# A change to a kernel

A Trainium2 kernel in Tile. Each change is traced through the code before it is run; then its result is given, and at the end why.

## The inputs

The reference program's inputs, by name, type and shape:

~~~text
x: float32 [8, 256, 256]
ctx_768: float32 [8, 256, 192]
mask_BxS2_bk0: bool [8, 256]
L0_attn_wq: float32 [16, 256, 16]
L0_attn_bq: float32 [16, 1, 16]
L0_attn_wk: float32 [16, 256, 16]
L0_attn_bk: float32 [16, 1, 16]
L0_attn_wv: float32 [16, 256, 16]
L0_attn_bv: float32 [16, 1, 16]
L0_attn_wo: float32 [256, 256]
L0_attn_bo: float32 [256]
L0_xattn_Wq: float32 [256, 256]
L0_xattn_bq: float32 [256]
L0_xattn_Wk: float32 [192, 256]
L0_xattn_bk: float32 [256]
L0_xattn_Wv: float32 [192, 256]
L0_xattn_bv: float32 [256]
L0_ffn_gate_w: float32 [256, 8]
L0_ffn_Wg: float32 [8, 256, 512]
L0_ffn_Wu: float32 [8, 256, 512]
L0_ffn_Wd: float32 [8, 512, 256]
L1_attn_Wq: float32 [256, 256]
L1_attn_bq: float32 [256]
L1_attn_Wk: float32 [256, 256]
L1_attn_bk: float32 [256]
L1_attn_Wv: float32 [256, 256]
L1_attn_bv: float32 [256]
L1_attn_Wo: float32 [256, 256]
L1_attn_bo: float32 [256]
L1_xattn_ln_x_g: float32 [192]
L1_xattn_ln_x_b: float32 [192]
L1_xattn_ln_l_g: float32 [256]
L1_xattn_ln_l_b: float32 [256]
L1_xattn_qn_g: float32 [64]
L1_xattn_kn_g: float32 [64]
L1_xattn_Wq: float32 [256, 256]
L1_xattn_Wkv: float32 [512, 192]
L1_xattn_Wlkv: float32 [512, 256]
L1_xattn_Wo: float32 [256, 256]
L1_xattn_bo: float32 [256]
L1_ffn_Wr: float32 [256, 8]
L1_ffn_W1: float32 [8, 256, 1024]
L1_ffn_b1: float32 [8, 1024]
L1_ffn_W2: float32 [8, 1024, 256]
L1_ffn_b2: float32 [8, 256]
L2_attn_w_qkv: float32 [256, 768]
L2_attn_w_out: float32 [256, 256]
L2_xattn_Wq: float32 [256, 512]
L2_xattn_Wk: float32 [192, 512]
L2_xattn_Wv: float32 [192, 512]
L2_xattn_Wo: float32 [512, 256]
L2_xattn_bo: float32 [256]
L2_ffn_Ws1: float32 [256, 128]
L2_ffn_Ws2: float32 [128, 256]
L2_ffn_W1: float32 [8, 256, 128]
L2_ffn_W2: float32 [8, 128, 256]
L2_ffn_Wr: float32 [256, 8]
L3_attn_Wq: float32 [256, 1024]
L3_attn_Wk: float32 [256, 1024]
L3_attn_Wv: float32 [256, 1024]
L3_attn_Wo: float32 [1024, 256]
L3_attn_rel_emb: float32 [32, 16]
L3_xattn_Wq: float32 [256, 1024]
L3_xattn_Wk: float32 [192, 1024]
L3_xattn_Wv: float32 [192, 1024]
L3_xattn_Wo: float32 [1024, 256]
L3_xattn_bo: float32 [256]
L3_ffn_shared_w1: float32 [1024, 256]
L3_ffn_shared_w2: float32 [256, 1024]
L3_ffn_experts_w1: float32 [8, 1024, 256]
L3_ffn_experts_w2: float32 [8, 256, 1024]
L3_ffn_gate_w: float32 [8, 256]
~~~

## The kernel

This version passes the check below. Parts that the changes do not touch are left out, as marked.

~~~python
from contextlib import ExitStack, contextmanager
import numpy as np
import concourse.bass as bass
import concourse.tile as tile
from concourse.ap import dram_disjoint_views
from concourse import mybir
from concourse.masks import make_identity
from concourse._compat import with_exitstack
F32 = mybir.dt.float32
I32 = mybir.dt.int32
U8 = mybir.dt.uint8
AF = mybir.ActivationFunctionType
ALU = mybir.AluOpType
AX = mybir.AxisListType
PSUM = bass.MemoryType.PSUM
P = 128
B, S, D, C = 8, 256, 256, 192
NT = S // P
NB2 = B // 2
# ... lines 20 to 25 stand in the diff
def decoder_kernel(ctx: ExitStack, tc: tile.TileContext, t: dict, out: bass.AP, run=range(12)):
    nc = tc.nc
    const = ctx.enter_context(tc.tile_pool(name="const", bufs=1))
    xpool = ctx.enter_context(tc.tile_pool(name="xpool", bufs=1))
    xtpool = ctx.enter_context(tc.tile_pool(name="xtpool", bufs=6))
    ring = ctx.enter_context(tc.tile_pool(name="ring", bufs=6))
    small = ctx.enter_context(tc.tile_pool(name="small", bufs=4))
    rows = ctx.enter_context(tc.tile_pool(name="rows", bufs=4))
    dram = ctx.enter_context(tc.tile_pool(name="dram", bufs=1, space=bass.MemoryType.DRAM))
    ps = ctx.enter_context(tc.tile_pool(name="ps", bufs=2, space=PSUM))
    by_layer = [None, {}]
    @contextmanager
    def banks(**alias):
        with tc.tile_pool(name="psl", bufs=2, space=PSUM, reuse_waits="tile") as pool:
            by_layer[:] = [pool, alias]
            yield
    def bank(tag, name):
        tag = by_layer[1].get(tag, tag)
        pool = ps if tag in ("mm", "av") else by_layer[0]
        return pool.tile([P, 512], F32, tag=tag, name=name)
    def two_banks(name):
        return by_layer[0].tile([P, 2, 512], F32, tag="st", name=name)
    ident = const.tile([P, P], F32, tag="ident", name="ident")
    make_identity(nc, ident)
    nhalf = const.tile([P, 24], F32, tag="nhalf", name="nhalf")
    nc.gpsimd.memset(nhalf, -0.5)
    iota8 = const.tile([P, 4, E8], F32, tag="iota8", name="iota8")
    nc.gpsimd.iota(iota8, pattern=[[0, 4], [1, E8]], base=0, channel_multiplier=0,
                   allow_small_or_imprecise_dtypes=True)
    sums5 = const.tile([P, 2, B], F32, tag="sums5", name="sums5")
    iotap = const.tile([P, 1], F32, tag="iotap", name="iotap")
    nc.gpsimd.iota(iotap, pattern=[[0, 1]], base=0, channel_multiplier=1,
                   allow_small_or_imprecise_dtypes=True)
    routed = {}
    TT = B * NT
    slots = dram.tile([E8 * B * S, D], F32, tag="slots", name="slots")
    given = dram.tile([NTILES * 256, D], F32, tag="given", name="given")
    cmask = const.tile([P, P], F32, tag="cmask", name="cmask")
    nc.gpsimd.memset(cmask, 0.0)
    nc.gpsimd.affine_select(out=cmask, in_=cmask, compare_op=ALU.is_ge, fill=NEG, base=0,
                            pattern=[[-1, P]], channel_multiplier=1)
    hc = const.tile([P, 6], F32, tag="hc", name="hc")
    nc.sync.dma_start(out=hc, in_=t["strips"])
    def load_cols(name, n):
        a = const.tile([P, n], F32, tag=name, name=f"c_{name}")
        nc.sync.dma_start(out=a, in_=t[name])
# ... lines 72 to 76 left out
    xs = []
    for b in range(B):
        xb = xpool.tile([P, NT, D], F32, tag=f"x{b}", name=f"x{b}")
        nc.sync.dma_start(out=xb, in_=t["x"][b].rearrange("(t p) d -> p t d", p=P))
        xs.append(xb)
    xT = [None] * NB2
    xT_next = [None] * NB2
    def wtile(name):
        return ring.tile([P, 2048], F32, tag="w", name=name)
    def wload(dst, src):
        nc.sync.dma_start(out=dst, in_=src)
    def wpart(w, c0, k, cols, src):
        p = src.shape[0] // k
        v = w[:p, c0:c0 + k * cols].rearrange("p (k c) -> p k c", k=k)
        wload(v, src.rearrange("(k p) c -> p k c", p=p))
# ... lines 92 to 116 left out
    def evac(dst, src):
        turn[0] += 1
        if turn[0] % 3 == 0:
            nc.scalar.copy(dst, src)
        else:
            dve.tensor_copy(dst, src)
    def leave(dst, src):
        if mybir.EngineType.DVE in chains:
            nc.scalar.copy(dst, src)
        else:
            evac(dst, src)
# ... lines 128 to 139 left out
    def transpose_x(b, name):
# ... lines 141 to 144 left out
        for c in range(2):
            for q in range(NT):
                transpose(tr[:, c * S + q * P:c * S + (q + 1) * P],
                                    xs[b][:, q, c * P:(c + 1) * P], ident)
        dst, src = xT_next[p][:, :, off:off + S], tr.rearrange("p (c s) -> p c s", c=2)
        if name == "l4":
            for c in range(2):
                nc.scalar.activation(dst[:, c, :], src[:, c, :], AF.Copy,
                                     accum_out=sums5[:, c, b:b + 1])
        else:
            leave(dst, src)
    def norm_stats(b, y, name):
        return (b, y) + rstd_of([y[:, q, :] for q in range(NT)], f"{name}_{b}")
    def norm_scaled(of):
        b, y, mv, rs = of
        for q in range(NT):
            dve.tensor_scalar(xs[b][:, q, :], y[:, q, :], mv[:, q, 0:1], rs[:, q:q + 1],
# ... lines 162 to 164 left out
    def finish(b, name, last):
        if last:
            nc.sync.dma_start(out=out[b].rearrange("(t p) d -> p t d", p=P), in_=xs[b])
        else:
            transpose_x(b, name)
    def norm_and_transpose(b, y, name, last):
        norm(b, y, name)
        finish(b, name, last)
# ... lines 173 to 190 left out
    def exp_scores(wk, sc, segs, sums, s0, name):
# ... lines 192 to 200 left out
        for i, (q, lo, hi) in enumerate(segs):
            nc.scalar.activation(ex[:, lo:hi], sc[:, lo:hi], AF.Exp, bias=nm[:, i:i + 1],
                                 accum_out=sums[:, q, s0:s0 + 1])
# ... lines 204 to 211 left out
    def softmax_av(wk, sc, segs, v, vcol, d, av, acol, sums, s0, name):
        n = segs[-1][2]
        ex = exp_scores(wk, sc, segs, sums, s0, name)
# ... lines 215 to 224 left out
        at = wk.tile([P, NT, 256], F32, tag="at", name=f"at_{name}", bufs=2)
# ... lines 226 to 230 left out
    def transposed(wk, at, name, aT_bufs=6):
# ... lines 232 to 247 left out
    def add_x(wk, b, po, bo, name):
        if bo is not None:
            xb = wk.tile([P, NT, D], F32, tag="xb", name=f"xb_{name}", bufs=2)
            nc.gpsimd.tensor_tensor(xb, xs[b], bo.unsqueeze(1).to_broadcast([P, NT, D]), ALU.add)
        else:
            xb = xs[b]
# ... lines 254 to 259 left out
    def attention16(li, kind, wq, wk_, wv, wo, tabs=None, kbias=None, bv=None, bo=None, last=False):
# ... lines 261 to 264 left out
        with tc.tile_pool(name=f"wk{li}", bufs=2) as wk:
            vpads, nms = [], []
            for i in range(2):
                vp = wk.tile([P, NT, H, 32], F32, tag=f"vp{i}", name=f"vp{li}_{i}", bufs=1)
                nc.gpsimd.memset(vp, 0.0)
                vpads.append(vp)
                nm = wk.tile([P, NT, P], F32, tag=f"nm{i}", name=f"nm{li}_{i}", bufs=1)
                nc.gpsimd.memset(nm, 0.0)
                nms.append(nm)
# ... lines 274 to 280 left out
            def masked(dst, src, i):
                scale = hc[:, 4 + i % 2:5 + i % 2] if i < 2 else hc[:, i % 2:i % 2 + 1]
                if tabs is not None:
                    dve.scalar_tensor_tensor(dst, src, scale, tabs[:, i], ALU.mult, ALU.add)
                elif kbias is not None:
                    for c in range(2):
                        nc.scalar.activation(dst[:, c, :], src[:, c, :], AF.Identity, scale=scale,
                                             bias=kbias[:, 2 * i + c:2 * i + c + 1])
                elif i < 2:
                    nc.scalar.activation(dst, src, AF.Copy, scale=scale)
                else:
                    nc.scalar.activation(dst, src, AF.Identity, scale=scale, bias=hc[:, i:i + 1])
# ... lines 293 to 314 left out
            def step(i, s, first=lambda: None):
                products = []
                if i + 1 < len(blocks):
# ... lines 318 to 321 left out
                    for q in range(NT):
                        n = P if causal and q == 0 else S
                        lo = q * P if causal else q * S
                        products.append([
# ... lines 326 to 340 left out
                first()
# ... lines 342 to 379 left out
            def attend(i, e, whats):
# ... lines 381 to 384 left out
                for what in whats:
                    for k in range(2):
                        for j in range(4):
                            h, r = 8 * c + 2 * j + e, 32 * j
                            q0 = P if causal and k == 1 else 0
                            first = e == 0 and what == 0 and k == 0
                            matmul(av[r:r + 32, what * S + q0:(what + 1) * S],
                                   vp[:, k, h, :] if what == 0 else ones[:, e, :],
                                   eTs[i, e, j // 2][:, j % 2, k * S:k * S + S - q0],
                                   start=first, stop=e == 1 and what == 1 and k == 1,
# ... lines 395 to 406 left out
            with order_of_text(mybir.EngineType.PE, mybir.EngineType.DVE):
# ... lines 408 to 415 left out
                for i, (b, c) in enumerate(blocks):
# ... lines 417 to 426 left out
                    else:
                        step(i, 0)
                        if b > 0:
                            norm_scaled(ys.pop(b - 1))
# ... lines 431 to 443 left out
                    if b > 0:
                        if c == 0:
                            po = project_out_mm([aTs.pop(b - 1)], wo, f"{li}_{b - 1}")
                        else:
                            finish(b - 1, f"l{li}", last)
# ... lines 449 to 460 left out
                norm(B - 1, project_out(wk, B - 1, [aTs.pop(B - 1)], wo, bo, f"{li}_{B - 1}"), f"l{li}")
                finish(B - 1, f"l{li}", last)
# ... lines 463 to 483 left out
    def unit_transposed(wk, blocks, name, eT=None):
# ... lines 485 to 491 left out
    def attention64(li, H, wq, wk_, wv, wo, scale, kv_of, bo=None, rel=None, last=False, behind=None):
        d = 64
        NG = H // 4
        with tc.tile_pool(name=f"wk{li}", bufs=3) as wk:
            bias = rel
            def project(b, g):
                src, kv = xTb(b), kv_of(b)
                gn = f"{li}_{b}_{g}"
                pq = proj_T(wq, src, g * 256, f"pq_{gn}")
# ... lines 501 to 533 left out
            def turn_over(n):
                ex = exs.pop(n)
                eTs[n] = unit_transposed(wk, [ex[:, 2 * i + q, k * P:(k + 1) * P] for i in range(2)
                                              for k in range(2) for q in range(NT)],
                                         "_".join(map(str, (li,) + units[n])))
            def attend(n):
# ... lines 540 to 543 left out
                av, eT = avs[b, g], eTs.pop(n)
# ... lines 545 to 550 left out
                if c == 1:
                    aT = wk.tile([P, 2, S], F32, tag="aT", name=f"aT_{li}_{b}_{g}", bufs=5)
                    evac(aT, av.rearrange("p (c s) -> p c s", c=2))
                    aTs.setdefault(b, []).append(aT)
                    if g == NG - 1:
                        y = project_out(wk, b, aTs.pop(b), wo, bo, f"{li}_{b}")
                        norm_and_transpose(b, y, f"l{li}", last)
                        if behind is not None:
                            behind(b)
# ... lines 560 to 569 left out
    def top2(L, n, name):
        vals, hots, ids = [], [], []
        cur = L
        for i in range(2):
# ... lines 574 to 583 left out
            vals.append(v)
            hots.append(hot)
            ids.append(ix)
# ... lines 587 to 611 left out
    def top2_gates(p, wr, gates, name, trunc):
        n = 2 * NT
        L = token_logits(xT[p], wr, name)
        vals, hots, _ = top2(L, n, name)
        probs = softmax2(vals, n, name)
        if trunc:
            cut = []
            for i, pr in enumerate(probs):
                c = small.tile([P, n], F32, tag=f"cut{i}", name=f"cut{i}_{name}")
                nc.vector.tensor_scalar(c, pr, 1.0, None, ALU.is_ge)
                cut.append(c)
# ... lines 623 to 631 left out
    def add_expert(p, h, nf, w2, gates, e, name):
        for half in range(2):
            b = 2 * p + half
            py = bank("av", f"py_{name}_{half}")
            for q in range(NT):
                i = half * NT + q
                for f in range(nf):
                    nc.tensor.matmul(py[:, q * D:(q + 1) * D], h[:, f, i * P:(i + 1) * P],
                                     w2[:, f, :], start=(f == 0), stop=(f == nf - 1))
            if gates is None:
                nc.vector.tensor_tensor(xs[b], py.rearrange("p (q d) -> p q d", q=NT), xs[b],
                                        ALU.add)
            else:
                for q in range(NT):
                    nc.vector.scalar_tensor_tensor(
                        xs[b][:, q, :], py[:, q * D:(q + 1) * D],
                        gates[:, half * NT + q, e:e + 1], xs[b][:, q, :], ALU.mult, ALU.add)
    def hidden(p, w1, f, tag, name):
        ph = bank(tag, name)
        for c in range(2):
            nc.tensor.matmul(ph, w1[:, c, f * P:(f + 1) * P], xT[p][:, c, :],
                             start=(c == 0), stop=(c == 1))
        return ph
    def weights16(name, ws):
        w = wtile(name)
        return [wpart(w, 512 * i, 2, 256, src) for i, src in enumerate(ws)]
    def add_biases16(w, table, name):
        tabs = w.rearrange("p (a c s) -> p a c s", a=4, c=2)
        wload(tabs, t[table])
        for i, n in enumerate(("bq", "bk")):
            col = load_cols(f"{name}_{n}", 2)
            for e in range(2):
                part = small.tile([P, 2], F32, tag="bm", name=f"bm_{name}_{n}{e}")
                j = e if n == "bk" else 4 + e
                nc.gpsimd.tensor_tensor(part, col, hc[:, j:j + 1].to_broadcast([P, 2]), ALU.mult)
                for c in range(2):
                    nc.gpsimd.tensor_scalar(tabs[:, 2 * i + e, c, :], tabs[:, 2 * i + e, c, :],
                                            part[:, c:c + 1], None, ALU.add)
        return tabs
    def l0_attn(last):
        wq, wk_, wv, wo = weights16("w0a", [t[f"L0_attn_{n}"] for n in ("wq", "wk", "wv", "wo")])
        kbias = const.tile([P, 4, 2], F32, tag="kb0", name="kb0")
        for i, n in enumerate(("bq", "bk")):
            col = load_cols(f"L0_attn_{n}", 2)
            for e in range(2):
                j = e if n == "bk" else 4 + e
                nc.gpsimd.tensor_tensor(kbias[:, 2 * i + e, :], col,
                                        hc[:, j:j + 1].to_broadcast([P, 2]), ALU.mult)
                if n == "bk":
                    nc.gpsimd.tensor_tensor(kbias[:, 2 + e, :], kbias[:, 2 + e, :],
                                            hc[:, 2 + e:3 + e].to_broadcast([P, 2]), ALU.add)
        attention16(0, "bias", wq, wk_, wv, wo, kbias=kbias.rearrange("p i c -> p (i c)"),
                    bv=load_row("L0_attn_bv", D), bo=load_row("L0_attn_bo", D), last=last)
    def clear_slots():
        routed["clear"] = True
        zero = wtile("zero")
        nc.gpsimd.memset(zero, 0.0)
        n = E8 * B * S // 16
        for i in range(16):
            nc.sync.dma_start(out=slots[i * n:(i + 1) * n].rearrange("(p r) d -> p (r d)", p=P), in_=zero)
    def l0_xattn(last):
        w = wtile("w0x")
        wq = wpart(w, 0, 2, 256, t["L0_xattn_Wq"])
        wk_ = wpart(w, 512, 2, 256, t["L0_xattn_Wk"])
        wv = wpart(w, 1024, 2, 256, t["L0_xattn_Wv"])
        bq, bk = load_cols("L0_xattn_bq", 2), load_cols("L0_xattn_bk", 2)
        bqs = const.tile([P, 2], F32, tag="bqs1", name="bqs1")
        nc.gpsimd.tensor_scalar(bqs, bq, 1.0 / 16.0, None, ALU.mult)
        bv = load_row("L0_xattn_bv", D)
        clear_slots()
        with tc.tile_pool(name="wk1", bufs=3) as wk:
            for b in range(B):
                nm = f"1_{b}"
                kv = ctxTb(b)
                pq = proj_T(wq, xTb(b), 0, f"pq_{nm}")
                qg = wk.tile([P, 2, S], F32, tag="qg", name=f"qg_{nm}")
                for c in range(2):
                    nc.scalar.activation(qg[:, c, :], pq[:, c * S:(c + 1) * S], AF.Identity,
                                         bias=bqs[:, c:c + 1], scale=1.0 / 16.0)
                pk = proj_T(wk_, kv, 0, f"pk_{nm}")
                kg = wk.tile([P, 2, S], F32, tag="kg", name=f"kg_{nm}")
                for c in range(2):
                    nc.vector.tensor_scalar(kg[:, c, :], pk[:, c * S:(c + 1) * S], bk[:, c:c + 1],
                                            None, ALU.add)
                pv = proj_tok(wv, kv, 0, f"pv_{nm}")
                vg = wk.tile([P, NT, D], F32, tag="vg", name=f"vg_{nm}")
                nc.vector.tensor_tensor(vg, pv.rearrange("p (q d) -> p q d", q=NT),
                                        bv.unsqueeze(1).to_broadcast([P, NT, D]), ALU.add)
                sc = bank("sc", f"sc_{nm}")
                for q in range(NT):
                    for c in range(2):
                        nc.tensor.matmul(sc[:, q * S:(q + 1) * S], qg[:, c, q * P:(q + 1) * P],
                                         kg[:, c, :], start=(c == 0), stop=(c == 1))
                av = bank("av", f"av_{nm}")
                sums = small.tile([P, NT, 1], F32, tag="sums", name=f"sums_{nm}")
                softmax_av(wk, sc, ALL_KEYS, vg, 0, D, av, 0, sums, 0, nm)
                rc = small.tile([P, NT, 1], F32, tag="rc", name=f"rc_{nm}")
                nc.vector.reciprocal(rc, sums)
                y = wk.tile([P, NT, D], F32, tag="y", name=f"y_{nm}", bufs=2)
                for q in range(NT):
                    nc.vector.scalar_tensor_tensor(y[:, q, :], av[:, q * D:(q + 1) * D], rc[:, q, :],
                                                   xs[b][:, q, :], ALU.mult, ALU.add)
                norm_and_transpose(b, y, "l1", last)
    def l0_ffn(last):
        NF = 4
        wr = load_router("L0_ffn_gate_w")
        with tc.tile_pool(name="wk2", bufs=2) as wk:
            gates = []
            for p in range(NB2):
# ... lines 741 to 753 left out
                gates.append(g)
            for e in range(E8):
                wa, wb = wtile(f"w2a_{e}"), wtile(f"w2b_{e}")
# ... lines 757 to 759 left out
                for p in range(NB2):
# ... lines 761 to 768 left out
                    if e == E8 - 1:
                        for half in range(2):
                            norm_and_transpose(2 * p + half, xs[2 * p + half], "l2", last)
    def l1_attn(last):
        wq, wk_, wv, wo = weights16("w3a", [t[f"L1_attn_{n}"] for n in ("Wq", "Wk", "Wv", "Wo")])
        tabs = add_biases16(wtile("w3t"), "alibi", "L1_attn")
        attention16(3, "alibi", wq, wk_, wv, wo, tabs=tabs, bv=load_row("L1_attn_bv", D),
                    bo=load_row("L1_attn_bo", D), last=last)
    def l1_xattn(last):
        H, d = 4, 64
        wa, wb = wtile("w4a"), wtile("w4b")
# ... lines 780 to 788 left out
        with tc.tile_pool(name="wk4", bufs=2) as wk:
            m32 = wk.tile([P, B * S // 4], I32, tag="m32", name="m32", bufs=1)
# ... lines 791 to 793 left out
            def front_stats(b):
# ... lines 795 to 797 left out
                front[b] = {"stats": [
                    (src, n, name) + rstd_of([src[:, q, :] for q in range(NT)], name)
                    for src, n, name in ((xs[b], D, f"l{nm}"), (cb, C, f"c{nm}"))]}
            def front_norms(b):
                nm, zs = f"4_{b}", []
                for src, n, name, mv, rs in front[b].pop("stats"):
                    z = wk.tile([P, NT, n], F32, tag=f"z{n}", name=f"z_{name}", bufs=1)
                    for q in range(NT):
                        dve.tensor_scalar(z[:, q, :], src[:, q, :], mv[:, q, 0:1], rs[:, q:q + 1],
                                          ALU.subtract, ALU.mult)
                    zs.append(z)
# ... lines 809 to 813 left out
            def front_sources(b):
                nm = f"4_{b}"
                for i, (z, w, tag) in enumerate(zip(front[b].pop("z"), (P, CK), ("lT", "cT"))):
# ... lines 817 to 852 left out
            def front_values(b):
                nm, f = f"4_{b}", front[b]
                vg = wk.tile([P, 2 * NT, 256], F32, tag="vg4", name=f"vg_{nm}")
                for i, (w, s) in enumerate(((wkv, f.pop("cT")), (wlkv, f.pop("lT")))):
# ... lines 857 to 860 left out
            def front_heads(b):
                nm, f = f"4_{b}", front[b]
                raw = f.pop("raw")
# ... lines 864 to 891 left out
            def turn_over(n):
                b, c, q = units[n]
                ex = exs.pop(n)[0]
# ... lines 895 to 899 left out
            def attend(n):
# ... lines 901 to 903 left out
                vg, eT = front[b]["v"], eTs.pop((b, c))
# ... lines 905 to 913 left out
                if c == 1:
                    aTs[b] = wk.tile([P, 2, S], F32, tag="aT", name=f"aT_4_{b}")
                    nc.scalar.copy(aTs[b], avs.pop(b).rearrange("p (c s) -> p c s", c=2))
                    del front[b]
            with order_of_text(mybir.EngineType.PE, mybir.EngineType.DVE):
# ... lines 919 to 925 left out
                for n in range(len(units) + 5):
# ... lines 927 to 929 left out
                    if j == 0 and b - 2 in ys:
                        norm_scaled(ys.pop(b - 2))
                    if b + 1 < B:
                        (front_sources, front_project, front_values, front_heads)[j](b + 1)
                    if b + 2 < B:
                        if j == 2:
                            front_stats(b + 2)
                        elif j == 3:
# ... lines 938 to 944 left out
                    if j == 3 and b > 0:
                        y = project_out(wk, b - 1, [aTs.pop(b - 1)], wo, bo, f"4_{b - 1}")
                        ys[b - 1] = norm_stats(b - 1, y, "l4")
                    if j == 0 and b > 1:
                        finish(b - 2, "l4", last)
                        if b == 2 and not last:
# ... lines 951 to 954 left out
    def choose(b0, b1):
        n = b1 - b0
        if not chosen:
            chosen["wr"] = load_router("L1_ffn_Wr")
            chosen["row"] = const.tile([P, 2, B], I32, tag="row5", name="row5")
# ... lines 960 to 971 left out
        vals, _, ids = top2(L, n, f"5_{b0}")
# ... lines 973 to 977 left out
    def fetch(j):
        got = []
        for n in ("w1", "w2", "b"):
            w = wtile(f"w5_{n}_{j}") if n != "b" else rows.tile([P, D + 8], F32, tag="row",
# ... lines 982 to 985 left out
            got.append(w)
        chosen["w", j] = got
    def l1_ffn(last):
# ... lines 989 to 996 left out
        with tc.tile_pool(name="wk5", bufs=2) as wk, order_of_text(mybir.EngineType.PE):
# ... lines 998 to 1014 left out
            def fall(j):
                b, k, h = j // 2, j % 2, hs.pop(j)
                _, w2, bs = chosen.pop(("w", j))
                w2, b2 = w2.rearrange("p (f d) -> p f d", f=NF), bs[:, :D]
                py = bank("av", f"py_5_{j}")
                for q in range(NT):
                    for f in range(NF):
                        matmul(py[:, q * D:(q + 1) * D], h[:, f, q * P:(q + 1) * P], w2[:, f, :],
                               start=(f == 0), stop=(f == NF - 1))
                ty = wk.tile([P, NT, D], F32, tag="ty", name=f"ty_5_{j}")
                nc.vector.tensor_tensor(ty, py.rearrange("p (q d) -> p q d", q=NT),
                                        b2.unsqueeze(1).to_broadcast([P, NT, D]), ALU.add)
                nc.vector.scalar_tensor_tensor(xs[b], ty, chosen["prob"][:, k, b:b + 1], xs[b],
                                               ALU.mult, ALU.add)
            for j in range(2 * B):
# ... lines 1030 to 1036 left out
                elif j == 1:
                    choose(4, B)
                if k == 0 and b > 0:
                    finish(b - 1, "l5", last)
                fall(j)
                if k == 1:
                    norm(b, xs[b], "l5")
            finish(B - 1, "l5", last)
    def l2_attn(last):
        wq, wk_, wv, wo = weights16("w6a", [t[f"L2_attn_{n}"] for n in ("wq", "wk", "wv", "w_out")])
        attention16(6, "causal", wq, wk_, wv, wo, last=last)
    def l2_xattn(last):
        wa, wb = wtile("w7a"), wtile("w7b")
# ... lines 1050 to 1054 left out
        attention64(7, 8, wq, wk_, wv, wo, 0.125, ctxTb, bo=load_row("L2_xattn_bo", D), last=last)
    def l2_ffn(last):
        wr = load_router("L2_ffn_Wr")
        tiles = [wtile("w8a"), wtile("w8b"), wtile("w8c")]
        w1s, w2s = [], []
        for e in range(E8 + 1):
            w, c0 = tiles[e // 4], (e % 4) * 512
            w1s.append(wpart(w, c0, 2, P, t["L2_ffn_Ws1"] if e == 0 else t["L2_ffn_W1"][e - 1]))
            w2s.append(wpart(w, c0 + 256, 1, D, t["L2_ffn_Ws2"] if e == 0 else t["L2_ffn_W2"][e - 1]))
        with tc.tile_pool(name="wk8", bufs=3) as wk:
# ... lines 1065 to 1080 left out
            count = small.tile([P, 1], I32, tag="count8", name="count8", bufs=1)
# ... lines 1082 to 1084 left out
            routed_ = nc.values_load(count[0:1, 0:1], min_val=0, max_val=2 * B * S)
            with tc.If(routed_ > 0):
# ... lines 1087 to 1089 left out
            for b in range(B):
                norm_and_transpose(b, xs[b], "l8", last)
    def relative_bias():
        W = S + P
        w = wtile("w9r")
        hot, emb, line = w[:32, 0:512], w[:32, 512:528], w[:16, 1024:1536]
# ... lines 1096 to 1103 left out
        for g in range(4):
            src = lines[4 * g:4 * g + 4]
            win = bass.AP(src.tensor, src.offset + P - 1, [[511, P], [512 * P, 4], [1, W]])
            nc.sync.dma_start(out=bias[:, 4 * g:4 * g + 4, :], in_=win)
        rel9.append(bias)
    def l3_attn(last):
        ws = [wtile(f"w9{c}") for c in "abcd"]
# ... lines 1111 to 1116 left out
        attention64(9, 16, wq, wk_, wv, wo, 1.0, xTb, rel=rel9[0], last=last)
    def l3_xattn(last):
        ws = [wtile(f"w10{c}") for c in "abcd"]
# ... lines 1120 to 1124 left out
        attention64(10, 16, wq, wk_, wv, wo, 0.125, ctxTb, bo=load_row("L3_xattn_bo", D), last=last,
                    behind=lambda b: route_pair(b // 2, xT_next[b // 2]) if b % 2 and not last else None)
    before = allones = k256 = e2048 = tile_no = place_no = None
    def route_setup():
        def keep(shape, name, dt=F32):
            return routed["pool"].tile(shape, dt, tag=name, name=f"{name}11")
        nonlocal before, allones, k256, e2048, tile_no, place_no
        before = keep([P, P], "before")
# ... lines 1133 to 1135 left out
        allones = keep([P, P], "allones")
        nc.gpsimd.memset(allones, 1.0)
        k256 = keep([P, E8], "k256")
        nc.gpsimd.tensor_scalar(k256, iota8[:, 0, :], 256.0, None, ALU.mult)
        e2048 = keep([P, E8], "e2048")
        nc.gpsimd.tensor_scalar(e2048, iota8[:, 0, :], float(B * S), None, ALU.mult)
        tile_no = keep([P, NTILES], "tile_no")
        nc.gpsimd.iota(tile_no, pattern=[[1, NTILES]], base=0, channel_multiplier=0,
                       allow_small_or_imprecise_dtypes=True)
        place_no = keep([P, NT], "place_no")
# ... lines 1146 to 1149 left out
        routed["keep"] = keep
        routed["wr"] = load_router("L3_ffn_gate_w")
        routed["hot"] = [keep([P, TT, E8], f"hot{k}") for k in range(2)]
        routed["share"] = [keep([P, TT], f"share{k}") for k in range(2)]
        routed["rank"] = keep([P, TT, E8], "rank")
        count = keep([P, E8], "count")
# ... lines 1156 to 1158 left out
    def route_pair(p, xTp):
        r, n, nm = routed, 2 * NT, f"11_{p}"
        part = slice(n * p, n * (p + 1))
        L = token_logits(xTp, r["wr"], nm)
        vals, hots, _ = top2(L, n, nm)
        both = small.tile([P, n, E8], F32, tag="both", name=f"both_{nm}")
        nc.vector.tensor_tensor(both, hots[0], hots[1], ALU.add)
        bank_ = bank("tr", f"rank_{nm}")
        flat = both.rearrange("p i e -> p (i e)")
        w = n * E8
        nc.tensor.matmul(bank_[:, 0:w], before, flat, start=True, stop=True)
        nc.tensor.matmul(bank_[:, w:2 * w], allones, flat, start=True, stop=True)
        pre = bank_[:, 0:w].rearrange("p (i e) -> p i e", e=E8)
        tot = bank_[:, w:2 * w].rearrange("p (i e) -> p i e", e=E8)
        for i in range(n):
            nc.vector.tensor_tensor(r["rank"][:, n * p + i, :], pre[:, i, :], r["count"], ALU.add)
            nc.vector.tensor_tensor(r["count"], tot[:, i, :], r["count"], ALU.add)
        place = small.tile([P, n, E8], F32, tag="place", name=f"place_{nm}")
        nc.vector.tensor_tensor(place, r["rank"][:, part, :],
                                e2048.unsqueeze(1).to_broadcast([P, n, E8]), ALU.add)
        for k in range(2):
            at = small.tile([P, n, E8], F32, tag=f"at{k}", name=f"at{k}_{nm}")
            nc.vector.tensor_tensor(at, hots[k], place, ALU.mult)
            row = small.tile([P, n], F32, tag=f"atr{k}", name=f"atr{k}_{nm}")
            nc.vector.tensor_reduce(row, at, AX.X, ALU.add)
            rowi = small.tile([P, n], I32, tag=f"ati{k}", name=f"ati{k}_{nm}")
            nc.vector.tensor_copy(rowi, row)
            for i in range(n):
                nc.gpsimd.indirect_dma_start(
                    out=r["views"][2 * (n * p + i) + k],
                    out_offset=bass.IndirectOffsetOnAxis(ap=rowi[:, i:i + 1], axis=0),
                    in_=xs[2 * p + i // NT][:, i % NT, :], in_offset=None)
            nc.gpsimd.tensor_copy(r["hot"][k][:, part, :], hots[k])
        for k, pr in enumerate(softmax2(vals, n, nm)):
            nc.gpsimd.tensor_copy(r["share"][k][:, part], pr)
    def route_tiles():
        keep, count = routed["keep"], routed["count"]
        over = keep([P, E8, E8], "over")
        nc.vector.tensor_tensor(over, count.unsqueeze(2).to_broadcast([P, E8, E8]),
                                k256.unsqueeze(1).to_broadcast([P, E8, E8]), ALU.is_gt)
        tiles = keep([P, E8], "tiles")
        nc.vector.tensor_reduce(tiles, over, AX.X, ALU.add)
        ends = [keep([P, 8 + E8], f"ends{k}") for k in range(2)]
        for c in ends:
            nc.gpsimd.memset(c[:, 0:8], 0.0)
        nc.vector.tensor_copy(ends[0][:, 8:], tiles)
        for k in range(3):
# ... lines 1206 to 1211 stand in the diff
        nc.vector.tensor_scalar(no, tile_no, last_, None, ALU.min)
        full = [P, NTILES, E8]
        of = keep(full, "of")
        past = keep(full, "past")
        nob = no.unsqueeze(2).to_broadcast(full)
        nc.vector.tensor_tensor(of, start.unsqueeze(1).to_broadcast(full), nob, ALU.is_le)
        nc.vector.tensor_tensor(past, end.unsqueeze(1).to_broadcast(full), nob, ALU.is_le)
        nc.vector.tensor_tensor(of, of, past, ALU.subtract)
        def of_tile(values, name):
            prod = keep(full, f"{name}p")
            nc.vector.tensor_tensor(prod, of, values.unsqueeze(1).to_broadcast(full), ALU.mult)
            v = keep([P, NTILES], name)
            nc.vector.tensor_reduce(v, prod, AX.X, ALU.add)
            return v
        wrow = of_tile(iota8[:, 0, :], "wrow")
        nc.vector.tensor_scalar(wrow, wrow, float(P), iotap, ALU.mult, ALU.add)
        wrowi = keep([P, NTILES], "wrowi", I32)
        nc.vector.tensor_copy(wrowi, wrow)
        base = keep([P, E8], "base")
        nc.vector.scalar_tensor_tensor(base, start, -256.0, e2048, ALU.mult, ALU.add)
        first = of_tile(base, "first")
        nc.vector.scalar_tensor_tensor(first, no, 256.0, first, ALU.mult, ALU.add)
        top = keep([P, E8], "top")
        nc.vector.scalar_tensor_tensor(top, count, 1.0, e2048, ALU.subtract, ALU.add)
        most = of_tile(top, "most")
        both = [P, NTILES, NT]
        xrow = keep(both, "xrow")
        nc.vector.tensor_tensor(xrow, first.unsqueeze(2).to_broadcast(both),
                                place_no.unsqueeze(1).to_broadcast(both), ALU.add)
        nc.vector.tensor_tensor(xrow, xrow, most.unsqueeze(2).to_broadcast(both), ALU.min)
        xrowi = keep(both, "xrowi", I32)
        nc.vector.tensor_copy(xrowi, xrow)
        where = []
        for k in range(2):
            hot, rank = routed["hot"][k], routed["rank"]
            if k == 0:
                nc.vector.scalar_tensor_tensor(rank, start.unsqueeze(1).to_broadcast([P, TT, E8]),
                                               256.0, rank, ALU.mult, ALU.add)
            nc.vector.tensor_tensor(hot, hot, rank, ALU.mult)
            at = keep([P, TT], f"back{k}")
            nc.vector.tensor_reduce(at, hot, AX.X, ALU.add)
# ... lines 1253 to 1259 stand in the diff
            routed["pool"] = ctx.enter_context(tc.tile_pool(name="route", bufs=1))
# ... lines 1261 to 1267 stand in the diff
            def fetch_weights(j):
                w = [wtile(f"w11{c}_{j}") for c in "ab"]
                for k in range(2):
                    nc.gpsimd.indirect_dma_start(
                        out=w[k], out_offset=None, in_=t[f"L3_ffn_w{k + 1}"],
                        in_offset=bass.IndirectOffsetOnAxis(ap=wrowi[:, j:j + 1], axis=0))
                fetched[j] = w
            def shared_weights(name):
                w = [wtile(f"w11{c}_{name}") for c in "ab"]
                wload(w[0].rearrange("p (c f) -> p c f", c=2),
                      t["L3_ffn_shared_w1"].rearrange("(c p) f -> p c f", p=P))
                wload(w[1].rearrange("p (f d) -> p f d", f=NF),
                      t["L3_ffn_shared_w2"].rearrange("(f p) d -> p f d", p=P))
                return w
            def perceptron(srcs, w, name):
                w1 = w[0].rearrange("p (c f) -> p c f", c=2)
                w2 = w[1].rearrange("p (f d) -> p f d", f=NF)
                h = wk.tile([P, NF, S], F32, tag="h", name=f"h11_{name}", bufs=3)
                for g in range(NF // 2):
                    ph = bank("mm" if g % 2 else "sc", f"ph11_{name}_{g}")
                    for i in range(2):
                        for c in range(2):
                            f = 2 * g + i
                            nc.tensor.matmul(ph[:, i * S:(i + 1) * S], w1[:, c, f * P:(f + 1) * P],
                                             srcs[c], start=(c == 0), stop=(c == 1))
                    nc.scalar.activation(h[:, 2 * g:2 * g + 2, :].rearrange("p a s -> p (a s)"), ph,
                                         AF.Silu)
                py = bank("av", f"py11_{name}")
                for q in range(NT):
                    for f in range(NF):
                        nc.tensor.matmul(py[:, q * D:(q + 1) * D], h[:, f, q * P:(q + 1) * P],
                                         w2[:, f, :], start=(f == 0), stop=(f == NF - 1))
                return py.rearrange("p (q d) -> p q d", q=NT)
            placed = {}
            def load_tile(j):
                xg = wk.tile([P, NT, D], F32, tag="xg", name=f"xg_{j}", bufs=3)
                for q in range(NT):
                    nc.gpsimd.indirect_dma_start(
                        out=xg[:, q, :], out_offset=None, in_=slots,
                        in_offset=bass.IndirectOffsetOnAxis(ap=xrowi[:, j, q:q + 1], axis=0))
                placed[j] = xg
            def turn_tile(j):
                xg = placed[j]
                tr = bank("tr", f"xgtr_{j}")
                for c in range(2):
                    for q in range(NT):
                        nc.tensor.transpose(tr[:, c * S + q * P:c * S + (q + 1) * P],
                                            xg[:, q, c * P:(c + 1) * P], ident)
                xgT = wk.tile([P, 2, S], F32, tag="xgT", name=f"xgT_{j}")
                nc.vector.tensor_copy(xgT, tr.rearrange("p (c s) -> p c s", c=2))
                placed[j] = [xgT[:, c, :] for c in range(2)]
            mixed, got = {}, {}
            def mix_tile(b):
                mixed[b] = wk.tile([P, NT, D], F32, tag="mix", name=f"mix_{b}", bufs=8)
                return mixed[b]
            def shared(b):
                py = perceptron(xTb(b), w, f"s{b}")
                src = mixed.get(b, xs[b])
                nc.vector.tensor_tensor(mixed.get(b) or mix_tile(b), py, src, ALU.add)
            def gather(b, k, q):
                if q == 0:
                    got[b, k] = wk.tile([P, NT, D], F32, tag=f"got{k}", name=f"got{k}_{b}", bufs=3)
                i = b * NT + q
                nc.gpsimd.indirect_dma_start(
                    out=got[b, k][:, q, :], out_offset=None, in_=given,
                    in_offset=bass.IndirectOffsetOnAxis(ap=where[k][:, i:i + 1], axis=0))
            def combine(b):
                src = mixed.get(b, xs[b])
                if b not in mixed:
                    mix_tile(b)
                for k in range(2):
                    for q in range(NT):
                        i = b * NT + q
                        nc.vector.scalar_tensor_tensor(mixed[b][:, q, :], got[b, k][:, q, :],
                                                       share[k][:, i:i + 1], src[:, q, :],
# ... lines 1343 to 1367 stand in the diff
                    n = -(-len(todo) // max(B - 1 - b, 1))
                    for item in todo[:n]:
                        gather(*item)
                        if item[1:] == (1, NT - 1):
                            combine(item[0])
                            if item[0] < b:
                                norm_and_transpose(item[0], mixed[item[0]], "l11", last)
                    todo = todo[n:]
                    ahead = b in mixed
                    shared(b)
                    if ahead:
                        norm_and_transpose(b, mixed[b], "l11", last)
                    else:
                        pace = small.tile([P, 1], F32, tag="pace", name=f"pace_{b}")
                        nc.gpsimd.tensor_copy(pace, mixed[b][:, 0, 0:1])
    ctxT = const.tile([CK, 2, B * S], F32, tag="ctxT", name="ctxT")
    def ctxTb(b):
        return [ctxT[:, c, b * S:(b + 1) * S] for c in range(2)]
    with banks():
        for b in range(B):
            transpose_x(b, "in")
    nc.sync.dma_start(out=ctxT, in_=t["ctxT"].rearrange("(c p) n -> p c n", p=CK))
    layers = [l0_attn, l0_xattn, l0_ffn, l1_attn, l1_xattn, l1_ffn,
              l2_attn, l2_xattn, l2_ffn, l3_attn, l3_xattn, l3_ffn]
    biases = ExitStack()
    pool9, rel9 = [], []
    for i in run:
        xT[:] = xT_next
        if i == 10:
            routed["pool"] = ctx.enter_context(tc.tile_pool(name="route", bufs=1))
        if i in (7, 9) and not pool9:
            pool9.append(biases.enter_context(tc.tile_pool(name="bias", bufs=1)))
        with banks(**({"tr": "mm", "sc": "mm"} if i in (0, 3, 4, 6, 7, 9, 10) else {})):
            layers[i](i == run[-1])
        if i == 9:
            biases.close()
def _cols(v, n):
    return np.ascontiguousarray(v.reshape(n, P).T)
def _strips():
    z = np.zeros((4, 32, 6), np.float32)
    z[:, :16, 0] = z[:, 16:, 1] = 1.0
    z[:, 17, 2] = z[:, 1, 3] = 1.0
    z[:, :, 4:] = 0.25 * z[:, :, :2]
    return z.reshape(P, 6)
def _tables():
    slopes = (1.0 / 2.0 ** (np.arange(16, dtype=np.float32) / np.float32(16))).astype(np.float32)
    pos = np.arange(S, dtype=np.float32)
    tab = np.zeros((P, 4, 2, S), np.float32)
    for h in range(16):
        c, j, e = h // 8, h % 8 // 2, h % 2
        r = 32 * j + 16 * (1 - e)
        tab[r + 1, 2 + e, c] = 1.0
        tab[r, e, c] = 1.0
        tab[r + 1, e, c] = -slopes[h] * pos
        tab[r, 2 + e, c] = slopes[h] * pos
    return tab
def _gains(f):
    g = np.zeros((P, 10), np.float32)
    for i, (n, w) in enumerate((("ln_l_g", P), ("ln_l_b", P), ("ln_x_g", CK), ("ln_x_b", CK))):
        g[:w, 2 * i:2 * i + 2] = f[f"L1_xattn_{n}"].reshape(2, w).T
    for i, n in enumerate(("qn_g", "kn_g")):
        g[:, 8 + i] = np.tile(f[f"L1_xattn_{n}"], 2)
    return g
def _buckets():
# ... lines 1432 to 1509 left out
~~~

## The check

Each version is built for the chip and then run in the instruction-level simulator with its race detector on. The run must end, and the outputs must be finite and agree with the reference within bounds. A version can fail by a data race, a semaphore race, a deadlock, NaN or inf, wrong values, a read of memory that it has not written, or a refusal by the build. The simulator fills memory that was never written with NaN and refuses most reads of bytes that still belong to an earlier tile. Tile gives a tile its slot at its first write; tiles of one tag take their slots in the order in which the code first writes them, while other ready work may be reordered; a deadlock over slots is found when the kernel is built. The race detector takes semaphore waits and drains, with what follows from them, as order. Queue order serves between TensorE's matmuls and transposes, except in the row-tile case below; on another engine it does not order a compute instruction's write after an earlier compute instruction's read, whatever the distance. It also counts as data races, when nothing orders them, two engines on one PSUM bank and 32-partition quadrant, reads included; two matmuls from different row tiles of one tiling mode into one bank and quadrant; and two Pool instructions in which different Q7 cores both read or both write the same 16 partitions, the cores being counted from each operand's start partition. A wait on an engine's compute instruction covers its earlier compute instructions. Most reads of SBUF or PSUM bytes last written under another tensor's name are refused, padding included.

## Change 1, to the kernel above

~~~diff
--- before.py
+++ after.py
@@ -20,6 +20,7 @@
 CK = C // 2
 E8 = 8
 NTILES = 2 * B * S // 256 + E8 - 1
+ALWAYS = 19
 NEG = -1.0e30
 LN_EPS = 1e-5
 @with_exitstack
@@ -1206,6 +1207,8 @@
             s_, d_ = ends[k % 2], ends[1 - k % 2]
             nc.vector.tensor_tensor(d_[:, 8:], s_[:, 8:], s_[:, 8 - 2 ** k:8 + E8 - 2 ** k], ALU.add)
         start, end = ends[1][:, 7:7 + E8], ends[1][:, 8:]
+        total = keep([P, 1], "total", I32)
+        nc.vector.tensor_copy(total, end[:, E8 - 1:])
         last_ = keep([P, 1], "lastt")
         nc.vector.tensor_scalar(last_, end[:, E8 - 1:], 1.0, None, ALU.subtract)
         no = keep([P, NTILES], "no")
@@ -1253,7 +1256,7 @@
             w = keep([P, TT], f"backi{k}", I32)
             nc.vector.tensor_copy(w, at)
             where.append(w)
-        return wrowi, xrowi, where
+        return wrowi, xrowi, where, total
     def l3_ffn(last):
         NF = 8
         if "pool" not in routed:
@@ -1261,7 +1264,7 @@
             route_setup()
             for p in range(NB2):
                 route_pair(p, xT[p])
-        wrowi, xrowi, where = route_tiles()
+        wrowi, xrowi, where, total = route_tiles()
         share = routed["share"]
         with tc.tile_pool(name="wk11", bufs=2) as wk:
             fetched = {}
@@ -1343,25 +1346,36 @@
                                                        ALU.mult, ALU.add)
                     src = mixed[b]
             FIRST = 3
+            def work_tiles(first, last_, behind=lambda: None):
+                for j in range(first, last_):
+                    if j + 2 < last_:
+                        load_tile(j + 2)
+                        fetch_weights(j + 2)
+                    elif j + 2 == last_:
+                        behind()
+                    if j + 1 < last_:
+                        turn_tile(j + 1)
+                    py = perceptron(placed.pop(j), fetched.pop(j), str(j))
+                    yo = wk.tile([P, NT, D], F32, tag="yo", name=f"yo_{j}")
+                    nc.vector.tensor_copy(yo, py)
+                    nc.sync.dma_start(out=given[j * 256:(j + 1) * 256].rearrange("(q p) d -> p q d", p=P), in_=yo)
+            def begin_tiles(first):
+                for j in range(first, first + 2):
+                    load_tile(j)
+                    fetch_weights(j)
             w = shared_weights("s0")
-            for j in range(2):
-                load_tile(j)
-                fetch_weights(j)
+            begin_tiles(0)
             for b in range(FIRST):
                 shared(b)
             turn_tile(0)
-            for j in range(NTILES):
-                if j + 2 < NTILES:
-                    load_tile(j + 2)
-                    fetch_weights(j + 2)
-                elif j + 2 == NTILES:
-                    w = shared_weights("s1")
-                if j + 1 < NTILES:
-                    turn_tile(j + 1)
-                py = perceptron(placed.pop(j), fetched.pop(j), str(j))
-                yo = wk.tile([P, NT, D], F32, tag="yo", name=f"yo_{j}")
-                nc.vector.tensor_copy(yo, py)
-                nc.sync.dma_start(out=given[j * 256:(j + 1) * 256].rearrange("(q p) d -> p q d", p=P), in_=yo)
+            used = nc.values_load(total[0:1, 0:1], min_val=0, max_val=NTILES)
+            with tc.If(used > ALWAYS):
+                begin_tiles(ALWAYS)
+                turn_tile(ALWAYS)
+                work_tiles(ALWAYS, NTILES)
+            again = []
+            work_tiles(0, ALWAYS, lambda: again.append(shared_weights("s1")))
+            w = again[0]
             todo = [(b, k, q) for b in range(B) for k in range(2) for q in range(NT)]
             for b in range(FIRST, B + 1):
                 if b < B:
~~~

### Trace

1. The diff, hunk by hunk.
- Hunk 1 adds `ALWAYS = 19`. `NTILES = 2*8*256//256 + 8 - 1 = 23`.
- Hunk 2 adds `total`, I32 `[P, 1]`, tag "total" in the `route` pool (bufs=1), written by VectorE from `end[:, 7:]`.
- Hunks 3 and 4 return and unpack `total`.
- Hunk 5 folds the loop into `work_tiles` and `begin_tiles`, adds `values_load` and `tc.If(used > ALWAYS)` over tiles 19 to 22, and places that block before `work_tiles(0, ALWAYS)`. Touched: ring tag "w" (bufs=6), `wk` tags "xg" (3), "xgT" (2), "h" (3), "yo" (2), PSUM tags "tr", "mm", "sc", "av" (2 each), DRAM `given` and `slots`.

2. `total`. The prefix loop runs k=0,1,2, and its destinations are `ends[1]`, `ends[0]`, `ends[1]`. So `end = ends[1][:, 8:]` is the inclusive prefix and column 7 is the number of tiles in use. VectorE writes an SBUF I32 tile from F32, as it does for `wrowi`; the values are small integers. 4096 assignments over 8 experts give between 16 and 23 tiles, inside `min_val=0, max_val=NTILES`. The write precedes `values_load` on the same tile. Nothing fails here.

3. State on entry to the If, in code order.
- `w = shared_weights("s0")`: two "w" tiles, last read by `shared(2)`, before the If.
- `begin_tiles(0)`: `xg_0`, `xg_1`, and `w11a_0`, `w11b_0`, `w11a_1`, `w11b_1`, all written by indirect DMA.
- `turn_tile(0)`: reads `xg_0`, writes `xgtr_0` and `xgT_0`.
- Still waiting for readers after the If: `xg_1` (read by `turn_tile(1)`), `xgT_0` (read by `perceptron(placed.pop(0), ...)`), and four "w" tiles (read by perceptrons 0 and 1).
- The instructions of an If block are scheduled as one unit and cannot be interleaved with instructions outside it. The readers above stand after it in the text and first write PSUM tiles of tags that the block writes too ("tr", "sc", "mm"), so their slots stay held across the block.

4. Tag "w", six slots, four held, two left once the "s0" pair is released.
- `begin_tiles(19)` writes `w11a_19`, `w11b_19`, which take the two free slots.
- `w11a_20` needs a third slot. One frees when perceptron 19 has read `w11a_19`.
- Question: can perceptron 19 run while later gathers on the Pool queue are blocked? It needs `xg_19`, `xgT_19` and both weight tiles of 19, all written ahead of `w11a_20`. It can, provided no other tag blocks it.
- Then 20 takes the pair, then 21, then 22. With two slots the ring serialises, but shows no cycle on its own.

5. Tag "xg", three slots, `xg_1` held, two left.
- `xg_19` and `xg_20` take them. At j=19, `load_tile(21)` needs the release of `xg_19`, whose last readers are the transposes of `turn_tile(19)`. These come earlier.
- At j=20, `xg_22` needs `xg_20` released by the transposes of `turn_tile(20)`, which need a "tr" bank only. `xgtr_19` is released by its VectorE copy.
- No cycle in this tag.

6. Tag "xgT". `xgT = wk.tile([P, 2, S], F32, tag="xgT", ...)` gives no `bufs`, so the pool's 2 applies. `xgT_0` is held, one slot is left.
- `turn_tile(19)` writes `xgT_19` into it.
- At j=19, `turn_tile(20)` stands before `perceptron(placed.pop(19), ...)`. `xgT_20` needs a slot: either that of `xgT_0`, read only after the If, or that of `xgT_19`, read by the "ph" matmuls of perceptron 19.
- Question: does the copy into `xgT_20` block those matmuls? They run on TensorE and read `xgT_19` and `w11a_19`. The transposes of 20 go to the second "tr" bank and do not need `xgT_20`. The matmuls of 19 therefore run, `xgT_19` is released, the VectorE copy proceeds, then `yo_19`.
- At j=20 the transposes of 21 need `xg_21`. In the text, `load_tile(21)` follows `fetch_weights(20)` on Pool, which needs perceptron 19 only. `load_tile(22)` follows `fetch_weights(21)`, which needs perceptron 20. The transposes of 22 stand after perceptron 20, so even text order holds no cycle. The transposes of 21 stand after perceptron 19.
- One slot is enough for the chain.

7. Steps 4 to 6 show a slot order that completes inside the block: two "w", two "xg", one "xgT". It relies on the "s0" pair, `xg_0` and the PSUM tiles of `shared(0..2)` being released before the block, which their readers allow. No slot deadlock follows from the printed lines. The margin is zero for "w" and "xgT", and how the builder hands slots across an If edge is not printed; the Trainium skill does not say.

8. Data when the block is taken (`used` 20 to 23). All 23 tiles are computed and all of `given` is written, tiles 19 to 22 first. Row ranges `j*256:(j+1)*256` are disjoint. `placed` and `fetched` use keys 19 to 22 inside, and 0 and 1 survive. `no = min(tile_no, last_)` clamps unused tiles as before. `w` inside `perceptron` is a parameter. Values match the old version.

9. Data when the block is skipped (`used` ≤ 19). Rows 4864 to 5887 of `given` are never written. `gather` names `in_=given`, but its rows are `where[k] = start*256 + rank`, and these lie below `used*256 ≤ 4864`. For an expert, rank < count ≤ 256·tiles, so each row falls in a tile below `used`. No unwritten row is addressed. Both branches are plausible: 16 tiles plus roughly half a tile of padding for each of 8 experts gives about 19 to 21.

10. The outer `work_tiles(0, 19)`.
- j=0 loads tile 2, turns tile 1, runs tile 0.
- j=9 loads 11, turns 10.
- j=16 loads 18. j=17 meets `j + 2 == last_` and calls `behind()`, so `again[0]` exists; live "w" tiles are 17, 18 and "s1", six in all.
- j=18 loads and turns nothing, and stores rows 4608 to 4863.
- `w = again[0]` is assigned in `l3_ffn`, so `shared` sees "s1" for b = 3 to 8.
- Inside the If, j=21 calls the empty default.

11. Ordering. No manual semaphore is added or removed. Slot reuse after the block (`w11a_2`, `xg_2`, `xgT_1`, `yo_0`) and the gathers from `given` depend on tile tracking across a block that may be skipped. `yo_22` is read by an SP DMA, and `yo_0` reuses a "yo" slot under the tile's release. The body of the If in `l2_ffn` is left out, so it gives no evidence on slot handling.

12. Weighing. No printed line forces a failure. The first risk, met at build, is a slot deadlock from tiles held across the If; steps 4 to 7 show an order that completes with the slots left. The riskiest new access is the gather from a partly written `given`, closed by `rank = start*256 + rank`, which keeps rows under `used*256`. The forecast is a pass, with a build-time deadlock or refusal as the main alternative.

Verdict before the run: it passes the check (chance of passing: 57 in 100).

### Result

The version deadlocked.

~~~text
DeadlockException: Deadlock detected!
Tile xg_19_22332 (needed by I-22331, BassTileConditionalBlock from kernel.py::1372) is waiting for a slot of tag 'xg' of pool 'wk11' (bufs=3); only 1 of that tag's slots is held (by xg_1_22163), but this control-flow block can't start until as many are free as its body uses.
If the tiles on a line above must be live at the same time, raise bufs= for their tag or give some of them another tag.
  line 1520, in kernel: with tile.TileContext(nc) as tc:
~~~

## Trying a fix

The message says that `xg_19` lacks a slot: `xg_1` holds one of three, and the If block starts only when as many are free as its body uses. The body writes `xg_19` to `xg_22`, four tiles over three slots, so it likely wants all three. `begin_tiles(0)` wrote `xg_1`, but only `turn_tile(1)`, after the block, reads it. The line at fault is `with tc.If(used > ALWAYS):` ahead of `work_tiles(0, ALWAYS)`. Tags "w" (`w11a_0` to `w11b_1`, eight more wanted) and "xgT" (`xgT_0`) have the same slip. Unless `bufs=` is raised, some of the tiles get another tag or the block's body is changed, the repair must leave all three tags free at the block. Placing it after tile 18 does so and keeps `given` first written outside it; `shared_weights("s1")` must then follow, or it holds two "w" slots.

~~~diff
--- before.py
+++ after.py
@@ -1347,11 +1347,9 @@
                     src = mixed[b]
             FIRST = 3
-            def work_tiles(first, last_, behind=lambda: None):
+            def work_tiles(first, last_):
                 for j in range(first, last_):
                     if j + 2 < last_:
                         load_tile(j + 2)
                         fetch_weights(j + 2)
-                    elif j + 2 == last_:
-                        behind()
                     if j + 1 < last_:
                         turn_tile(j + 1)
@@ -1369,4 +1367,5 @@
                 shared(b)
             turn_tile(0)
+            work_tiles(0, ALWAYS)
             used = nc.values_load(total[0:1, 0:1], min_val=0, max_val=NTILES)
             with tc.If(used > ALWAYS):
@@ -1374,7 +1373,5 @@
                 turn_tile(ALWAYS)
                 work_tiles(ALWAYS, NTILES)
-            again = []
-            work_tiles(0, ALWAYS, lambda: again.append(shared_weights("s1")))
-            w = again[0]
+            w = shared_weights("s1")
             todo = [(b, k, q) for b in range(B) for k in range(2) for q in range(NT)]
             for b in range(FIRST, B + 1):
~~~

After tile 18 every "xg", "xgT", "w", "h" and "yo" tile has met its last reader in the text, and the PSUM banks of perceptron 18 are read out. The block can therefore find all its slots free, and the "s1" pair takes slots only afterwards. What remains is the body's own rotation, such as four "xg" over three slots and eight "w" over six, and the gathers from a `given` partly written under the If. A pass is more likely than not. Chance of passing: 77 in 100.

The patched version passed the check.

The pass confirms that the block can start once no "xg", "xgT" or "w" tile is live across it; the patched version was not run on a chip. The patch cures the fault for the check. It gives up loading "s1" beside tile 17 and placing the block ahead of tiles 0 to 18. No run tested "w", "xgT" or the first write of `given` alone, so whether those needed mending is unproven.

## Why change 1 failed

The rule comes from the message: this control-flow block starts only when as many slots of the tag are free as its body uses. Running first the reader that would free the held tile does not help: its transposes write a "tr" bank whose tile follows the block's in code order, so block and reader wait for each other. The first kernel had the same early loads, but no If stood between them and their readers.

On a chip. The build stops while the instructions are being ordered, so no program exists and nothing reaches a chip.

The trace in hindsight. Step 3 listed the held tiles correctly. Step 5 then wrote "three slots, `xg_1` held, two left" and "No cycle in this tag". It assumed that a block can start on the free slots and rotate through them as straight-line code does. Steps 4 and 6 assumed the same for "w" and "xgT".

Step 7 admitted that slot handling at an If edge was unknown, yet concluded "No slot deadlock follows from the printed lines", and step 12 forecast a pass on that. The printed code showed the exposure: four "xg" tiles inside a block that step 3 itself called one unit, `bufs=3`, and `xg_1` read only afterwards. Three tags stood in that position.

Step 4 is wrong that the inputs of perceptron 19 are "all written ahead of `w11a_20`": `xgT_19` is written by `turn_tile(ALWAYS)`, which stands after `begin_tiles(ALWAYS)` and so after `w11a_20`. Step 10 is wrong in "b = 3 to 8": `shared(b)` stands under `if b < B:`, so b runs from 3 to 7. The deadlock kept steps 8 and 9 from being tested on this change; the patched version keeps their row arithmetic and passed, but its result does not show which branch ran.

To carry over. When a change puts a `tc.If` between a tile's write and its last read, check each tag that the body also allocates: where, as here for "xg", "xgT" and "w", the body uses no tile of the tag that was written before it, the slots free at entry must cover the slots that the whole body uses. For "xg" that was all three slots of the tag, not one per tile: the patched version's block writes four "xg" tiles and passes. An order that would complete inside the block on fewer slots does not count.
